# A change to a kernel

A Trainium2 kernel in raw Bass. Each change is traced through the code before it is run; then its result is given, and at the end why.

## The inputs

The reference program's inputs, by name, type and shape:

~~~text
dense_ctx: float32 [512, 16]
ids: int32 [512, 39]
tbl_0: float32 [1250, 16]
tbl_1: float32 [1000, 16]
tbl_2: float32 [125000, 16]
tbl_3: float32 [1250, 16]
tbl_4: float32 [1250, 16]
tbl_5: float32 [125000, 16]
tbl_6: float32 [125000, 16]
tbl_7: float32 [125000, 16]
tbl_8: float32 [125000, 16]
tbl_9: float32 [1250, 16]
tbl_10: float32 [1250, 16]
tbl_11: float32 [12500, 16]
tbl_12: float32 [12500, 16]
tbl_13: float32 [1000, 16]
tbl_14: float32 [1000, 16]
tbl_15: float32 [12500, 16]
tbl_16: float32 [1250, 16]
tbl_17: float32 [1250, 16]
tbl_18: float32 [12500, 16]
tbl_19: float32 [12500, 16]
tbl_20: float32 [12500, 16]
tbl_21: float32 [1250, 16]
tbl_22: float32 [12500, 16]
tbl_23: float32 [125000, 16]
tbl_24: float32 [125000, 16]
tbl_25: float32 [1250, 16]
tbl_26: float32 [125000, 16]
tbl_27: float32 [1250, 16]
tbl_28: float32 [12500, 16]
tbl_29: float32 [1000, 16]
tbl_30: float32 [125000, 16]
tbl_31: float32 [125000, 16]
tbl_32: float32 [12500, 16]
tbl_33: float32 [1000, 16]
tbl_34: float32 [125000, 16]
tbl_35: float32 [1000, 16]
tbl_36: float32 [1250, 16]
tbl_37: float32 [1250, 16]
tbl_38: float32 [12500, 16]
W_top1: float32 [272, 512]
b_top1: float32 [512]
W_top2: float32 [512, 256]
b_top2: float32 [256]
W_top3: float32 [256, 1]
L0_rec_w0: float32 [39, 39, 128]
L0_rec_w1: float32 [39, 64, 128]
L0_rec_w2: float32 [39, 64, 128]
L0_rec_b0: float32 [128]
L0_rec_b1: float32 [128]
L0_rec_b2: float32 [128]
~~~

## The kernel

This version passes the check below.

~~~python
import numpy as np
import concourse.bass as bass
from concourse import mybir
from contextlib import ExitStack
B, F, D = 512, 39, 16
SIZES = [1250, 1000, 125000, 1250, 1250, 125000, 125000, 125000, 125000, 1250, 1250, 12500, 12500,
         1000, 1000, 12500, 1250, 1250, 12500, 12500, 12500, 1250, 12500, 125000, 125000, 1250,
         125000, 1250, 12500, 1000, 125000, 125000, 12500, 1000, 125000, 1000, 1250, 1250, 12500]
S, HALF = 128, 64
BC = 32
N = BC * D
C = B // BC
GP, GB = 128, 10
FULL, PART = 120, 6
assert FULL * GB + (GP - FULL) * PART == F * BC and PART <= GB
T1 = -(-F // 2)
COPIES = 3
ROWS = COPIES * F
assert HALF - 1 + 2 * T1 - 1 < ROWS
T0 = 7
TURNED = 5
ANCHORS = [(0, 32, 12), (32, 2, 44), (34, 30, 14), (HALF, 9, 5), (73, 6, 6), (79, F, 1), (118, 10, 31)]
def row_of(e, t):
    return T1 + (t + TURNED) % (T1 - 1) if e else t
def field_of(p, t):
    return (p % HALF + row_of(p // HALF, t)) % F
def anchor_of(p):
    first, _, row = next(a for a in reversed(ANCHORS) if a[0] <= p)
    return (row + p - first) % F
def pairs_of_layer0():
    found = {}
    for t in range(T0):
        for p in range(S if t < T0 - 1 else HALF):
            pair = frozenset((anchor_of(p), field_of(p, t)))
            found.setdefault(pair, (p, t))
    assert len(found) == F * (F + 1) // 2
    return found
PARTS = [(0, 4), (4, 8), (8, 14), (14, T1)]
FIRST_PARTS = [(0, 2), (2, 4), (4, T0), (T0, 10), (10, 14), (14, 17), (17, T1)]
assert all(row_of(1, end - 1) - row_of(1, first) == end - 1 - first for first, end in PARTS)
def parts_new(index, parts):
    layer, t, n = BODY[index][:3]
    if index in PAIRED:
        n += BODY[index + 1][2]
    before = {u for i in range(STARTS[layer], index) for u in range(BODY[i][1], BODY[i][1] + BODY[i][2])}
    return [q for q, (first, end) in enumerate(parts)
            if before.isdisjoint(range(first, end)) and not set(range(t, t + n)).isdisjoint(range(first, end))]
DENSE = 16
H1, H2 = 512, 256
WHOLE, LOW_DVE, LOW_POOL = "whole", "low part by VectorE", "low part by GpSimd"
STACKED = "whole, its second tile split and stacked"
ALONE = "one tile of 64 partitions, split and stacked"
LETTER = {"w": WHOLE, "d": LOW_DVE, "p": LOW_POOL, "h": STACKED, "s": ALONE}
KINDS = {1: "wpwpwppwdh", 0: "wsdw", 2: "wwpwpdpwph"}
def groups_of(layer, tiles, partitions):
    found, t = [], 0
    for letter in KINDS[layer]:
        if letter == "s":
            found.append((layer, tiles - 1, 1, partitions[-1:], ALONE))
            tiles -= 1
            continue
        n = min(2, tiles - t)
        found.append((layer, t, n, partitions[t:t + n], LETTER[letter]))
        t += n
    assert t == tiles
    return found
L1_GROUPS = groups_of(1, T1, [S] * (T1 - 1) + [HALF])
L0_GROUPS = groups_of(0, T0, [S] * (T0 - 1) + [HALF])
L2_GROUPS = groups_of(2, T1, [S] * (T1 - 1) + [HALF])
BODY = L1_GROUPS + L0_GROUPS + L2_GROUPS
N1, N0 = len(L1_GROUPS), len(L0_GROUPS)
LAYER0 = range(N1, N1 + N0)
SPLIT = [i for i, g in enumerate(BODY) if g[4] in (LOW_DVE, LOW_POOL)]
STACKS = [i for i, g in enumerate(BODY) if g[4] in (STACKED, ALONE)]
STARTS = {1: 0, 0: N1, 2: N1 + N0}
ENDS = {1: N1 - 1, 0: N1 + N0 - 1, 2: len(BODY) - 1}
RINGED = [i for i, g in enumerate(BODY) if g[4] != LOW_DVE]
RING = 8
PART_RING = 3
TURN = -(-len(RINGED) // RING) * RING
PART_TURN = -(-len(SPLIT) // PART_RING) * PART_RING
WHOLES = [i for i, g in enumerate(BODY) if g[4] in (WHOLE, STACKED)]
WEIGHT_ORDER = [*LAYER0, *range(N1), *range(N1 + N0, len(BODY))]
PAIRED = [0,2]
assert all(RINGED.index(i) % 2 == 0 and RINGED.index(i + 1) == RINGED.index(i) + 1 for i in PAIRED)
assert all(BODY[i][:1] == BODY[i + 1][:1] and BODY[i][3] == BODY[i + 1][3] for i in PAIRED)
GATHERS = {1: 1, 6: 9}
assert sum(GATHERS.values()) == GB
LOW_LAG = 1
LATE = (LOW_DVE, STACKED, ALONE)
COUNTED = {
    "all": lambda g: True,
    "split": lambda g: g[4] in (LOW_DVE, LOW_POOL),
    "stacked": lambda g: g[4] in (STACKED, ALONE),
    LOW_DVE: lambda g: g[4] == LOW_DVE,
    LOW_POOL: lambda g: g[4] == LOW_POOL,
}
def count(what, c, index):
    counts = COUNTED[what]
    in_layer0 = sum(counts(BODY[i]) for i in LAYER0)
    here = sum(counts(g) for g in BODY[:index + 1])
    if isinstance(c, int) and c == -1:
        return here - sum(counts(g) for g in L1_GROUPS)
    if isinstance(c, int) and c == C - 1 and index >= N1 + N0:
        here -= in_layer0
    return c * sum(counts(g) for g in BODY) + (in_layer0 + here)
def before_in_slot(c, position, ring, turn, members):
    back = 0
    while True:
        position -= ring
        if position < 0:
            position, back = position + turn, back + 1
        if position >= len(members):
            continue
        index = members[position]
        if isinstance(c, int):
            if c - back < -1:
                return None
            if c - back == -1 and index not in LAYER0:
                continue
            if c - back == C - 1 and index in LAYER0:
                continue
        return c - back, index
def dlrm_cin_kernel(nc, ids, base, tables, dense, w0a, w0b, b0, bx0, w1, b1, bx1, w2, b2,
                    wt1, bt1, wt2, bt2, wt3, out):
    fp32, fp32r, i32 = mybir.dt.float32, mybir.dt.float32r, mybir.dt.int32
    ALU, ACT, AX = mybir.AluOpType, mybir.ActivationFunctionType, mybir.AxisListType
    RELU = ACT.Relu
    ctx = ExitStack()
    with ctx:
        def sb(name, shape, dt=fp32):
            return ctx.enter_context(nc.sbuf_tensor(name, shape, dt))
        def bank(name):
            return ctx.enter_context(nc.psum_tensor(name, [128, N], fp32))
        def sem(name):
            return ctx.enter_context(nc.semaphore(name))
        x0_rows = nc.dram_tensor("x0_rows", [C, ROWS, N], fp32, kind="Internal")
        ids_sb = sb("ids_sb", [GP, C * GB], i32)
        base_sb = sb("base_sb", [GP, GB], i32)
        rows_sb = sb("rows_sb", [GP, C * GB], i32)
        gathered = sb("gathered", [GP, 2, GB * D])
        x0_same = sb("x0_same", [128, N])
        x0_rep = sb("x0_rep", [128, 2 * T1, N])
        products = sb("products", [128, RING, 2, N])
        high = sb("high", [128, PART_RING, 2, N], fp32r)
        low = sb("low", [128, PART_RING, 2, N], fp32r)
        stacks = sb("stacks", [128, len(STACKS), N], fp32r)
        w_whole = sb("w_whole", [128, len(WHOLES), 2, S])
        w_stack_high = sb("w_stack_high", [128, len(STACKS), S], fp32r)
        w_stack_low = sb("w_stack_low", [S, len(STACKS), S], fp32r)
        w_high = sb("w_high", [128, len(SPLIT), 2, S], fp32r)
        w_low = sb("w_low", [128, len(SPLIT), 2, S], fp32r)
        b0_sb, bx0_sb = sb("b0_sb", [128, 1]), sb("bx0_sb", [128, 1])
        b1_sb, bx1_sb = sb("b1_sb", [128, 1]), sb("bx1_sb", [128, 1])
        b2_sb = sb("b2_sb", [128, 1])
        direct01 = sb("direct01", [128, N])
        direct2 = sb("direct2", [128, N])
        logit01 = sb("logit01", [128, B])
        logit2 = sb("logit2", [128, B])
        bt1_sb = sb("bt1_sb", [128, H1 // 128])
        bt2_sb = sb("bt2_sb", [128, H2 // 128])
        def staged(first, p, tiles):
            flat = x0_rep[0:p, T1:2 * T1, :].rearrange("p t n -> p (t n)")
            return flat[:, first * S:(first + tiles) * S].rearrange("p (t s) -> p t s", s=S)
        w0a_sb, w0b_sb, w0_sb = staged(0, S, T0), staged(T0, S, T0), staged(2 * T0, S, T0)
        w1_sb, w2_sb = staged(3 * T0, 128, T1), staged(3 * T0 + T1, 128, T1)
        w_sb = [w0_sb, w1_sb, w2_sb]
        wt1_sb = x0_rep[:, 0:2, 0:H1]
        wt1d_sb = x0_rep[0:DENSE, 2, 0:H1]
        dense_sb = x0_rep[0:DENSE, 3, 0:B]
        wt2_sb = x0_rep[:, 4:8, 0:H2]
        wt3_sb = x0_rep[:, 8, 0:H2 // 128]
        hidden1 = products[:, 0:2, :, :].rearrange("p a b n -> p (a b) n")
        hidden2 = products[:, 2, :, :]
        y_sb = products[0:1, 3, 0, :]
        z = [bank("z0"), bank("z1"), bank("z2")]
        xk = [bank("xk0"), bank("xk1")]
        x0_bank = bank("x0_bank")
        d_products = ctx.enter_context(nc.psum_tensor("d_products", [128, 2, N], fp32))
        z_hidden1 = [x0_bank, z[0], xk[0], z[1]]
        z_hidden2 = [d_products[:, 0, :], d_products[:, 1, :]]
        z_y = xk[1]
        ids_loaded = sem("ids_loaded")
        rows_made = sem("rows_made")
        gather_done = [sem("gather_done0"), sem("gather_done1")]
        x0_written = sem("x0_written")
        w0_loaded = sem("w0_loaded")
        w0_added = sem("w0_added")
        w1_loaded = sem("w1_loaded")
        w2_loaded = sem("w2_loaded")
        w_rounded = sem("w_rounded")
        w_copied = sem("w_copied")
        biases_loaded = sem("biases_loaded")
        x0_ready = sem("x0_ready")
        top_loaded = sem("top_loaded")
        same_loaded = sem("same_loaded")
        first_loaded = [sem(f"first_loaded{q}") for q in range(len(FIRST_PARTS))]
        rep_loaded = [sem(f"rep_loaded{q}") for q in range(len(PARTS))]
        made = sem("made")
        rounded = sem("rounded")
        low_by = {LOW_DVE: sem("low_by_dve"), LOW_POOL: sem("low_by_pool")}
        stack_rounded, stack_low = sem("stack_rounded"), sem("stack_low")
        w_stack_rounded, w_stack_made = sem("w_stack_rounded"), sem("w_stack_made")
        used = sem("used")
        xk0_ready, xk1_ready = sem("xk0_ready"), sem("xk1_ready")
        direct0_ready, direct1_ready = sem("direct0_ready"), sem("direct1_ready")
        direct2_ready = sem("direct2_ready")
        logit01_ready, logit2_ready = sem("logit01_ready"), sem("logit2_ready")
        hidden1_done, hidden1_ready = sem("hidden1_done"), sem("hidden1_ready")
        hidden2_done, hidden2_ready = sem("hidden2_done"), sem("hidden2_ready")
        y_done, y_ready = sem("y_done"), sem("y_ready")
        stored = sem("stored")
        def write_x0(engine, c):
            engine.wait_ge(gather_done[c % 2], 16 * GB * (c // 2 + 1))
            for first, n, entries in ((0, FULL, GB), (FULL, GP - FULL, PART)):
                row = first * GB * D // N
                dst = x0_rows[bass.ds(c, 1), row:row + 1, :]
                dst = bass.AP(dst.tensor, dst.offset + first * GB * D % N,
                              [[entries * D, n], [F * N, COPIES], [1, entries * D]])
                src = gathered[first:first + n, c % 2, 0:entries * D]
                engine.dma_start(dst, src.unsqueeze(1).broadcast_to([n, COPIES, entries * D])) \
                    .then_inc(x0_written, 16)
        def load_same(engine, c, runs=ANCHORS):
            for p, n, row in runs:
                src = x0_rows[bass.ds(c, 1), row:row + 1, 0:N]
                src = bass.AP(src.tensor, src.offset, [[N, n], [1, N]])
                engine.dma_start(x0_same[p:p + n, :], src).then_inc(same_loaded, 16)
        def load_replicated(engine, c, e, part, loaded):
            first, end = part
            src = x0_rows[bass.ds(c, 1), row_of(e, first):row_of(e, first) + 1, :]
            src = bass.AP(src.tensor, src.offset, [[N, HALF], [1, (end - first) * N]])
            dst = x0_rep[e * HALF:(e + 1) * HALF, c % 2 * T1 + first:c % 2 * T1 + end, :]
            engine.dma_start(dst.rearrange("p t n -> p (t n)"), src).then_inc(loaded, 16)
        def part_slot(index):
            return SPLIT.index(index) % PART_RING
        def product(index, p, n):
            if index in RINGED:
                return products[0:p, RINGED.index(index) % RING, 0:n, :]
            return d_products[0:p, 0:n, :]
        def wait_slot(engine, c, index):
            if index not in RINGED:
                earlier = count(LOW_DVE, c, index) - 1
                if not (isinstance(earlier, int) and earlier == 0):
                    engine.wait_ge(low_by[LOW_DVE], earlier)
                return
            before = before_in_slot(c, RINGED.index(index), RING, TURN, RINGED)
            if before:
                kind = BODY[before[1]][4]
                if kind == LOW_POOL:
                    engine.wait_ge(low_by[kind], count(kind, *before))
                else:
                    engine.wait_ge(used, count("all", *before))
        def wait_part_slot(engine, c, index):
            before = before_in_slot(c, SPLIT.index(index), PART_RING, PART_TURN, SPLIT)
            if before:
                engine.wait_ge(used, count("all", *before))
        def low_part(engine, ops, c, index):
            _, _, n, (p, *_), kind = BODY[index]
            wait_part_slot(engine, c, index)
            engine.wait_ge(rounded, count("split", c, index))
            slot = part_slot(index)
            ops.tensor_tensor(low[0:p, slot, 0:n, :], product(index, p, n),
                              high[0:p, slot, 0:n, :].bitcast(fp32), ALU.subtract).then_inc(low_by[kind], 1)
        block = ctx.enter_context(nc.Block())
        WRITES = 2
        HELD = 5
        @block.sync
        def _(sp):
            sp.dma_start(ids_sb[:, :], ids).then_inc(ids_loaded, 16)
            sp.dma_start(w0a_sb, w0a).then_inc(w0_loaded, 16)
            sp.dma_start(w0b_sb, w0b).then_inc(w0_loaded, 16)
            write_x0(sp, 0)
            sp.wait_ge(x0_written, 16 * WRITES)
            load_same(sp, 0, ANCHORS[0::2])
            load_replicated(sp, 0, 0, FIRST_PARTS[0], first_loaded[0])
            for q in range(1, len(FIRST_PARTS)):
                if q == HELD:
                    sp.wait_ge(first_loaded[q - 2], 32)
                for e in range(2):
                    load_replicated(sp, 0, e, FIRST_PARTS[q], first_loaded[q])
            sp.wait_ge(x0_written, 16 * WRITES * 2)
            sp.wait_ge(x0_ready, 1)
            load_same(sp, 1)
            sp.wait_ge(w_copied, len(WHOLES) + len(SPLIT))
            sp.wait_ge(w_stack_made, len(STACKS))
            for q, part in enumerate(PARTS):
                for e in range(2):
                    load_replicated(sp, 1, e, part, rep_loaded[q])
            sp.wait_ge(made, count("all", -1, N1 + N0 - 1))
            for c in range(2, C):
                write_x0(sp, c)
                sp.wait_ge(x0_written, 16 * WRITES * (c + 1))
                sp.wait_ge(x0_ready, c)
                load_same(sp, c)
                for q, part in enumerate(PARTS):
                    sp.wait_ge(rep_loaded[q], 32 * (c - 1))
                    sp.wait_ge(made, count("all", c - 2, N1 + N0 + (part[1] - 1) // 2))
                    for e in range(2):
                        load_replicated(sp, c, e, part, rep_loaded[q])
            sp.wait_ge(made, count("all", C - 2, len(BODY) - 1))
            sp.dma_start(dense_sb, dense).then_inc(top_loaded, 16)
            sp.dma_start(wt1_sb, wt1[0:256, :].rearrange("(t p) m -> p t m", p=128)).then_inc(top_loaded, 16)
            sp.dma_start(wt1d_sb, wt1[256:256 + DENSE, :]).then_inc(top_loaded, 16)
            sp.dma_start(wt2_sb, wt2.rearrange("(t p) m -> p t m", p=128)).then_inc(top_loaded, 16)
            sp.dma_start(wt3_sb, wt3).then_inc(top_loaded, 16)
            sp.wait_ge(y_ready, 1)
            sp.dma_start(out.rearrange("b a -> a b"), y_sb).then_inc(stored, 16)
            sp.wait_ge(stored, 16)
        @block.gpsimd
        def _(pool):
            def gather(c, j):
                row = rows_sb[:, c * GB + j:c * GB + j + 1]
                pool.indirect_dma_start(out=gathered[:, c % 2, j * D:(j + 1) * D], out_offset=None, in_=tables,
                                        in_offset=bass.IndirectOffsetOnAxis(ap=row, axis=0)) \
                    .then_inc(gather_done[c % 2], 16)
            def body(c):
                sent = 0
                for index in range(len(BODY)):
                    if BODY[index][4] == LOW_POOL and not (c == C - 1 and index in LAYER0):
                        low_part(pool, nc.gpsimd, c, index)
                    if index in GATHERS and c + 2 < C:
                        if sent == 0:
                            pool.wait_ge(x0_written, 16 * WRITES * (c + 1))
                        for j in range(sent, sent + GATHERS[index]):
                            gather(c + 2, j)
                        sent += GATHERS[index]
            pool.wait_ge(ids_loaded, 32)
            nc.gpsimd.tensor_tensor(rows_sb[:, :].rearrange("p (c j) -> p c j", j=GB),
                                    ids_sb[:, :].rearrange("p (c j) -> p c j", j=GB),
                                    base_sb[:, :].unsqueeze(1).broadcast_to([GP, C, GB]),
                                    ALU.add).then_inc(rows_made, 1)
            pool.wait_ge(rows_made, 1)
            for c in range(2):
                for j in range(GB):
                    gather(c, j)
            for index in LAYER0:
                if BODY[index][4] == LOW_POOL:
                    low_part(pool, nc.gpsimd, -1, index)
            for c in range(C):
                body(c)
        @block.vector
        def _(dve):
            def paired(c, index):
                return index in PAIRED and not (isinstance(c, int) and c == 0)
            def multiply(c, index):
                layer, t, n, (p, *_), _ = BODY[index]
                pair = paired(c, index)
                slots = product(index, p, n)
                if pair:
                    n += BODY[index + 1][2]
                    slot = RINGED.index(index) % RING
                    slots = products[0:p, slot:slot + 2, :, :].rearrange("p a b n -> p (a b) n")
                if layer == 0:
                    half = (c + 1) % 2
                    row = x0_bank[0:p, :]
                else:
                    half = c % 2
                    row = xk[layer - 1][0:p, :]
                rep = x0_rep[0:p, bass.ds(half * T1 + t, n), 0:N]
                nc.vector.tensor_tensor(slots, rep, row.unsqueeze(1).broadcast_to([p, n, N]),
                                        ALU.mult).then_inc(made, 1 + pair)
            def logits01(c):
                dve.wait_ge(direct1_ready, c + 1)
                nc.vector.tensor_reduce(logit01[:, bass.ds(c * BC, BC)],
                                        direct01[:, :].rearrange("s (b d) -> s b d", d=D),
                                        axis=AX.X, op=ALU.add).then_inc(logit01_ready, 1)
            def logits2(c):
                dve.wait_ge(direct2_ready, c + 1)
                nc.vector.tensor_reduce(logit2[:, bass.ds(c * BC, BC)],
                                        direct2[:, :].rearrange("s (b d) -> s b d", d=D),
                                        axis=AX.X, op=ALU.add).then_inc(logit2_ready, 1)
            def make_low(c, index):
                index %= len(BODY)
                if index in STACKS:
                    dve.wait_ge(stack_rounded, count("stacked", c, index))
                    at = STACKS.index(index)
                    nc.vector.tensor_tensor(stacks[HALF:128, at, :], product(index, HALF, BODY[index][2])[:, BODY[index][2] - 1, :],
                                            stacks[0:HALF, at, :].bitcast(fp32), ALU.subtract).then_inc(stack_low, 1)
                else:
                    low_part(dve, nc.vector, c, index)
            def wait_first(index):
                for q in parts_new(index, FIRST_PARTS):
                    dve.wait_ge(first_loaded[q], 32)
            def body(c, indices):
                late = []
                if not (isinstance(c, int) and c < 1):
                    late = [(c - 1, i - len(BODY)) for i in range(len(BODY) - LOW_LAG, len(BODY))
                            if BODY[i][4] in LATE]
                for index in indices:
                    layer, t, n, _, kind = BODY[index]
                    if layer == 1:
                        if index == STARTS[1]:
                            dve.wait_ge(xk0_ready, c + 1)
                        if isinstance(c, int) and c == 0:
                            wait_first(index)
                        else:
                            for q in parts_new(index, PARTS):
                                dve.wait_ge(rep_loaded[q], 32 * c)
                    if layer == 0:
                        if index == STARTS[0]:
                            dve.wait_ge(x0_ready, c + 2)
                        if isinstance(c, int) and c == -1:
                            wait_first(index)
                        else:
                            for q in parts_new(index, PARTS):
                                dve.wait_ge(rep_loaded[q], 32 * (c + 1))
                    if index == STARTS[2]:
                        while late:
                            make_low(*late.pop(0))
                        dve.wait_ge(xk1_ready, c + 1)
                    if kind == LOW_DVE:
                        while late:
                            make_low(*late.pop(0))
                    if not paired(c, index - 1):
                        wait_slot(dve, c, index)
                        if paired(c, index):
                            wait_slot(dve, c, index + 1)
                        multiply(c, index)
                    if kind in LATE:
                        late.append((c, index))
                    while late and late[0][1] <= index - LOW_LAG:
                        make_low(*late.pop(0))
                    if index == 8 and not (isinstance(c, int) and c == 0):
                        logits2(c - 1)
                    if index == N1 + N0 + 3:
                        logits01(c)
                if isinstance(c, int) and c in (-1, C - 1):
                    while late:
                        make_low(*late.pop(0))
            everything = range(len(BODY))
            dve.wait_ge(w0_loaded, 32)
            nc.vector.tensor_tensor(w0_sb, w0a_sb, w0b_sb, ALU.add).then_inc(w0_added, 1)
            dve.wait_ge(w0_added, 1)
            for n_taken, index in enumerate(WEIGHT_ORDER):
                layer, t, n, (p, *_), kind = BODY[index]
                if index == 0:
                    dve.wait_ge(gather_done[0], 16 * GB)
                    dve.wait_ge(w1_loaded, 16)
                if index == N1 + N0:
                    dve.wait_ge(w2_loaded, 16)
                if index in WHOLES:
                    nc.vector.tensor_copy(w_whole[0:p, WHOLES.index(index), 0:n, :],
                                          w_sb[layer][0:p, t:t + n, :]).then_inc(w_copied, 1)
                elif index in SPLIT:
                    at = SPLIT.index(index)
                    dve.wait_ge(w_rounded, sum(i in SPLIT for i in WEIGHT_ORDER[:n_taken + 1]))
                    nc.vector.tensor_tensor(w_low[0:p, at, 0:n, :], w_sb[layer][0:p, t:t + n, :],
                                            w_high[0:p, at, 0:n, :].bitcast(fp32),
                                            ALU.subtract).then_inc(w_copied, 1)
            for at, index in enumerate(STACKS):
                layer, t = BODY[index][:2]
                dve.wait_ge(w_stack_rounded, at + 1)
                nc.vector.tensor_tensor(w_stack_low[:, at, :], w_sb[layer][:, t + BODY[index][2] - 1, :],
                                        w_stack_high[:, at, :].bitcast(fp32), ALU.subtract) \
                    .then_inc(w_stack_made, 1)
            body(-1, LAYER0)
            body(0, everything)
            with dve.Fori(1, C - 1) as c:
                body(c, everything)
            body(C - 1, [i for i in everything if i not in LAYER0])
            logits2(C - 1)
        @block.tensor
        def _(pe):
            def contract(c, index):
                layer, t, n, partitions, kind = BODY[index]
                out = z[layer][:, :]
                first, last = index == STARTS[layer], index == ENDS[layer]
                if kind in (STACKED, ALONE):
                    stack = STACKS.index(index)
                    if kind == STACKED:
                        pe.wait_ge(made, count("all", c, index))
                        nc.tensor.matmul(out, w_whole[:, WHOLES.index(index), 0, :], product(index, 128, 1)[:, 0, :],
                                         start=False, stop=False)
                    pe.wait_ge(stack_low, count("stacked", c, index))
                    nc.tensor.matmul(out, w_stack_high[:, stack, :], stacks[:, stack, :], start=first, stop=False)
                    mm = nc.tensor.matmul(out, w_stack_low[:, stack, :], stacks[:, stack, :],
                                          start=False, stop=last)
                elif kind == WHOLE:
                    at = WHOLES.index(index)
                    pe.wait_ge(made, count("all", c, index))
                    for i, p in enumerate(partitions):
                        mm = nc.tensor.matmul(out, w_whole[0:p, at, i, :], product(index, p, n)[:, i, :],
                                              start=(first and i == 0), stop=(last and i == n - 1))
                else:
                    at, part = SPLIT.index(index), part_slot(index)
                    pe.wait_ge(rounded, count("split", c, index))
                    for i, p in enumerate(partitions):
                        nc.tensor.matmul(out, w_high[0:p, at, i, :], high[0:p, part, i, :],
                                         start=(first and i == 0), stop=False)
                        nc.tensor.matmul(out, w_low[0:p, at, i, :], high[0:p, part, i, :], start=False, stop=False)
                    pe.wait_ge(low_by[kind], count(kind, c, index))
                    for i, p in enumerate(partitions):
                        mm = nc.tensor.matmul(out, w_high[0:p, at, i, :], low[0:p, part, i, :],
                                              start=False, stop=(last and i == n - 1))
                mm.then_inc(used, 1)
            def body(c, indices):
                first = isinstance(c, int) and c == 0
                for index in indices:
                    if index == STARTS[0] and not (isinstance(c, int) and c < 0):
                        pe.wait_ge(direct0_ready, c + 1)
                    if index == STARTS[1] and not first:
                        pe.wait_ge(direct1_ready, c)
                    if index == STARTS[2] and not first:
                        pe.wait_ge(direct2_ready, c)
                    contract(c, index)
            everything = range(len(BODY))
            pe.wait_ge(w_copied, len(WHOLES) + len(SPLIT))
            pe.wait_ge(w_stack_made, len(STACKS))
            body(-1, LAYER0)
            body(0, everything)
            with pe.Fori(1, C - 1) as c:
                body(c, everything)
            body(C - 1, range(N1))
            def add_logits(m, source, logits, cols, stop=False):
                return nc.tensor.matmul(z_hidden1[m][:, cols], wt1_sb[:, source, m * 128:(m + 1) * 128],
                                        logits[:, cols], start=False, stop=stop)
            before_last, of_last = slice(0, B - BC), slice(B - BC, B)
            pe.wait_ge(top_loaded, 16 * 5)
            pe.wait_ge(direct0_ready, C)
            pe.wait_ge(logit01_ready, C - 1)
            pe.wait_ge(logit2_ready, C - 1)
            for m in range(H1 // 128):
                if z_hidden1[m] is z[1]:
                    pe.wait_ge(direct1_ready, C)
                nc.tensor.matmul(z_hidden1[m][:, :], wt1d_sb[:, m * 128:(m + 1) * 128], dense_sb,
                                 start=True, stop=False)
                add_logits(m, 0, logit01, before_last)
                add_logits(m, 1, logit2, before_last)
            body(C - 1, range(N1 + N0, len(BODY)))
            pe.wait_ge(logit01_ready, C)
            for m in range(H1 // 128):
                add_logits(m, 0, logit01, of_last)
            pe.wait_ge(logit2_ready, C)
            for m in range(H1 // 128):
                add_logits(m, 1, logit2, of_last, stop=True).then_inc(hidden1_done, 1)
            for k in range(H1 // 128):
                pe.wait_ge(hidden1_ready, k + 1)
                for m in range(H2 // 128):
                    mm = nc.tensor.matmul(z_hidden2[m], wt2_sb[:, k, m * 128:(m + 1) * 128], hidden1[:, k, :],
                                          start=(k == 0), stop=(k == H1 // 128 - 1))
                    if k == H1 // 128 - 1:
                        mm.then_inc(hidden2_done, 1)
            for k in range(H2 // 128):
                pe.wait_ge(hidden2_ready, k + 1)
                mm = nc.tensor.matmul(z_y[0:1, :], wt3_sb[:, k:k + 1], hidden2[:, k, :],
                                      start=(k == 0), stop=(k == H2 // 128 - 1))
            mm.then_inc(y_done, 1)
        @block.scalar
        def _(act):
            act.dma_start(base_sb[:, :], base).then_inc(ids_loaded, 16)
            act.dma_start(b0_sb[:, :], b0).then_inc(biases_loaded, 16)
            act.dma_start(bx0_sb[:, :], bx0).then_inc(biases_loaded, 16)
            act.dma_start(b1_sb[:, :], b1).then_inc(biases_loaded, 16)
            act.dma_start(bx1_sb[:, :], bx1).then_inc(biases_loaded, 16)
            act.dma_start(b2_sb[:, :], b2).then_inc(biases_loaded, 16)
            for staging, w, loaded in ((w1_sb, w1, w1_loaded), (w2_sb, w2, w2_loaded)):
                act.dma_start(staging, w).then_inc(loaded, 16)
            act.dma_start(bt1_sb[:, :], bt1).then_inc(biases_loaded, 16)
            act.dma_start(bt2_sb[:, :], bt2).then_inc(biases_loaded, 16)
            def relu(out, in_, bias):
                return nc.scalar.activation(out, in_, RELU, bias=bias)
            def round_high(c, index):
                _, _, n, (p, *_), _ = BODY[index]
                if index in STACKS:
                    at = STACKS.index(index)
                    if not (isinstance(c, int) and c == (-1 if index in LAYER0 else 0)):
                        act.wait_ge(used, count("all", c - 1, index))
                    act.wait_ge(made, count("all", c, index))
                    nc.scalar.activation(stacks[0:HALF, at, :], product(index, HALF, n)[:, n - 1, :],
                                         ACT.Copy).then_inc(stack_rounded, 1)
                    return
                slot = part_slot(index)
                wait_part_slot(act, c, index)
                act.wait_ge(made, count("all", c, index))
                nc.scalar.activation(high[0:p, slot, 0:n, :], product(index, p, n),
                                     ACT.Copy).then_inc(rounded, 1)
            def copy_same(c):
                act.wait_ge(same_loaded, 16 * len(ANCHORS) * (c + 1))
                if not (isinstance(c, int) and c == 0):
                    act.wait_ge(made, count("all", c - 2, N1 + N0 - 1))
                nc.scalar.activation(x0_bank[:, :], x0_same[:, :], ACT.Copy).then_inc(x0_ready, 1)
            def after_layer0(c):
                act.wait_ge(used, count("all", c, N1 + N0 - 1))
                relu(xk[0][HALF:S, :], z[0][HALF:S, :], bx0_sb[HALF:S, :])
                relu(xk[0][0:HALF, :], z[0][HALF:S, :], bx0_sb[HALF:S, :]).then_inc(xk0_ready, 1)
                if not (isinstance(c, int) and c < 0):
                    act.wait_ge(logit01_ready, c + 1)
                relu(direct01[0:HALF, :], z[0][0:HALF, :], b0_sb[0:HALF, :]).then_inc(direct0_ready, 1)
            def after_layer1(c):
                act.wait_ge(used, count("all", c, N1 - 1))
                relu(xk[1][0:HALF, :], z[1][0:HALF, :], bx1_sb[0:HALF, :])
                relu(xk[1][HALF:S, :], z[1][0:HALF, :], bx1_sb[0:HALF, :]).then_inc(xk1_ready, 1)
                relu(direct01[HALF:S, :], z[1][HALF:S, :], b1_sb[HALF:S, :]).then_inc(direct1_ready, 1)
            def after_layer2(c, first=False):
                act.wait_ge(used, count("all", c, len(BODY) - 1))
                if not first:
                    act.wait_ge(logit2_ready, c)
                relu(direct2[:, :], z[2][:, :], b2_sb[:, :]).then_inc(direct2_ready, 1)
            def body(c):
                first, last = isinstance(c, int) and c == 0, isinstance(c, int) and c == C - 1
                for index in range(len(BODY)):
                    if index == 2 and not last:
                        copy_same(c + 1)
                    if index == 3 and not first:
                        after_layer2(c - 1, first=isinstance(c, int) and c == 1)
                    if index == N1 + 3:
                        after_layer1(c)
                    if index == N1 + N0 + 3 and not last:
                        after_layer0(c)
                    if index in SPLIT + STACKS and not (last and index in LAYER0):
                        round_high(c, index)
            for n_taken, index in enumerate(WEIGHT_ORDER):
                layer, t, n, (p, *_), kind = BODY[index]
                if index == N1:
                    act.wait_ge(w0_added, 1)
                if index == 0:
                    act.wait_ge(w1_loaded, 16)
                if index == N1 + N0:
                    act.wait_ge(w2_loaded, 16)
                if index in STACKS:
                    nc.scalar.activation(w_stack_high[:, STACKS.index(index), :], w_sb[layer][:, t + n - 1, :],
                                         ACT.Copy).then_inc(w_stack_rounded, 1)
                if index in SPLIT:
                    nc.scalar.activation(w_high[0:p, SPLIT.index(index), 0:n, :],
                                         w_sb[layer][0:p, t:t + n, :], ACT.Copy).then_inc(w_rounded, 1)
            act.wait_ge(biases_loaded, 16 * 7)
            act.wait_ge(x0_written, 16 * WRITES)
            load_same(act, 0, ANCHORS[1::2])
            load_replicated(act, 0, 1, FIRST_PARTS[0], first_loaded[0])
            copy_same(0)
            for index in LAYER0:
                if index in SPLIT + STACKS:
                    round_high(-1, index)
            write_x0(act, 1)
            after_layer0(-1)
            body(0)
            body(1)
            with act.Fori(2, C - 2) as c:
                body(c)
            body(C - 2)
            body(C - 1)
            after_layer2(C - 1)
            for m in range(H1 // 128):
                act.wait_ge(hidden1_done, m + 1)
                relu(hidden1[:, m, :], z_hidden1[m][:, :], bt1_sb[:, m:m + 1]).then_inc(hidden1_ready, 1)
            for m in range(H2 // 128):
                act.wait_ge(hidden2_done, m + 1)
                relu(hidden2[:, m, :], z_hidden2[m], bt2_sb[:, m:m + 1]).then_inc(hidden2_ready, 1)
            act.wait_ge(y_done, 1)
            nc.scalar.activation(y_sb, z_y[0:1, :], ACT.Copy).then_inc(y_ready, 1)
def kernel(**inputs):
    import numpy as _np
    import concourse.bacc as _bacc
    from concourse import mybir as _mybir
    from concourse.bass_utils import run_bass_kernel_spmd as _run
    a = {k: _np.asarray(v) for k, v in inputs.items()}
    p, j = _np.arange(GP)[:, None], _np.arange(GB)[None, :]
    entry = _np.where(p < FULL, p * GB + j, FULL * GB + (p - FULL) * PART + _np.minimum(j, PART - 1))
    field, batch = entry // BC, entry % BC
    ids = a["ids"][_np.arange(C)[None, :, None] * BC + batch[:, None, :], field[:, None, :]].reshape(GP, C * GB)
    starts = _np.concatenate([[0], _np.cumsum(SIZES)[:-1]]).astype(_np.int32)
    base = starts[field]
    tables = _np.concatenate([a[f"tbl_{f}"] for f in range(F)], axis=0)
    at0a, at0b = _np.full((S, T0), F * F), _np.full((S, T0), F * F)
    for p, t in pairs_of_layer0().values():
        x, y = anchor_of(p), field_of(p, t)
        at0a[p, t] = x * F + y
        if x != y:
            at0b[p, t] = y * F + x
    at0a[HALF:, T0 - 1], at0b[HALF:, T0 - 1] = at0a[:HALF, T0 - 1], at0b[:HALF, T0 - 1]
    p, t = _np.arange(S)[:, None], _np.arange(T1)[None, :]
    p = _np.where((p >= HALF) & (t == T1 - 1), p - HALF, p)
    fields = _np.array([[field_of(a, b) for b in range(T1)] for a in range(S)])
    at1 = fields[p, t] * HALF + p % HALF
    order = _np.concatenate([_np.arange(HALF, S), _np.arange(HALF)])
    w0 = _np.concatenate([a["L0_rec_w0"].reshape(F * F, S), _np.zeros((1, S), _np.float32)])[:, order]
    b0, b1 = a["L0_rec_b0"][order], a["L0_rec_b1"]
    arrays = {
        "ids": ids, "base": base, "tables": tables, "dense": a["dense_ctx"].T,
        "w0a": w0[at0a], "w0b": w0[at0b],
        "b0": b0.reshape(S, 1), "bx0": _np.tile(b0[HALF:], 2).reshape(S, 1),
        "w1": a["L0_rec_w1"].reshape(F * HALF, S)[at1], "b1": b1.reshape(S, 1), "bx1": _np.tile(b1[:HALF], 2).reshape(S, 1),
        "w2": a["L0_rec_w2"].reshape(F * HALF, S)[at1], "b2": a["L0_rec_b2"].reshape(S, 1),
        "wt1": a["W_top1"], "bt1": a["b_top1"].reshape(H1 // 128, 128).T,
        "wt2": a["W_top2"], "bt2": a["b_top2"].reshape(H2 // 128, 128).T,
        "wt3": a["W_top3"].reshape(H2 // 128, 128).T,
    }
    nc = _bacc.Bacc("TRN2", target_bir_lowering=False, num_devices=1)
    sent, args = {}, []
    for name, v in arrays.items():
        v = _np.ascontiguousarray(v)
        sent[f"in_{name}"] = v
        args.append(nc.dram_tensor(f"in_{name}", v.shape, _mybir.dt.from_np(v.dtype), kind="ExternalInput").ap())
    args.append(nc.dram_tensor("out_y", (B, 1), _mybir.dt.float32, kind="ExternalOutput").ap())
    dlrm_cin_kernel(nc, *args)
    return _run(nc, [sent], core_ids=[0]).results[0]["out_y"]
~~~

## The check

Each version is built for the chip and then run in the instruction-level simulator with its race detector on. The run must end, and the outputs must be finite and agree with the reference within bounds. A version can fail by a data race, a semaphore race, a deadlock, NaN or inf, wrong values, a read of memory that it has not written, or a refusal by the build. The simulator fills memory that was never written with NaN and refuses most reads of bytes that still belong to an earlier tile. The race detector takes semaphore waits and drains, with what follows from them, as order. Queue order serves between TensorE's matmuls and transposes, except in the row-tile case below; on another engine it does not order a compute instruction's write after an earlier compute instruction's read, whatever the distance. It also counts as data races, when nothing orders them, two engines on one PSUM bank and 32-partition quadrant, reads included; two matmuls from different row tiles of one tiling mode into one bank and quadrant; and two Pool instructions in which different Q7 cores both read or both write the same 16 partitions, the cores being counted from each operand's start partition. A wait on an engine's compute instruction covers its earlier compute instructions. Most reads of SBUF or PSUM bytes last written under another tensor's name are refused, padding included.

## Change 1, to the kernel above

~~~diff
--- before.py
+++ after.py
@@ -36,8 +36,9 @@
     assert len(found) == F * (F + 1) // 2
     return found
 PARTS = [(0, 4), (4, 8), (8, 14), (14, T1)]
-FIRST_PARTS = [(0, 2), (2, 4), (4, T0), (T0, 10), (10, 14), (14, 17), (17, T1)]
-assert all(row_of(1, end - 1) - row_of(1, first) == end - 1 - first for first, end in PARTS)
+FIRST_PARTS = [(4, 6), (0, 4), (6, 10), (10, 14), (14, 17), (17, T1)]
+SELECTED = [0, 1, 6, 2, 3]
+assert all(row_of(1, end - 1) - row_of(1, first) == end - 1 - first for first, end in PARTS + FIRST_PARTS)
 def parts_new(index, parts):
     layer, t, n = BODY[index][:3]
     if index in PAIRED:
@@ -87,6 +88,9 @@
 GATHERS = {1: 1, 6: 9}
 assert sum(GATHERS.values()) == GB
 LOW_LAG = 1
+SEL_SLOT = 0
+assert all(RINGED.index(i) % RING != SEL_SLOT for i in LAYER0 if i in RINGED)
+WARM = min(WHOLES.index(i) for i in LAYER0 if i in WHOLES)
 LATE = (LOW_DVE, STACKED, ALONE)
 COUNTED = {
     "all": lambda g: True,
@@ -122,7 +126,7 @@
                 continue
         return c - back, index
 def dlrm_cin_kernel(nc, ids, base, tables, dense, w0a, w0b, b0, bx0, w1, b1, bx1, w2, b2,
-                    wt1, bt1, wt2, bt2, wt3, out):
+                    wt1, bt1, wt2, bt2, wt3, sel, out):
     fp32, fp32r, i32 = mybir.dt.float32, mybir.dt.float32r, mybir.dt.int32
     ALU, ACT, AX = mybir.AluOpType, mybir.ActivationFunctionType, mybir.AxisListType
     RELU = ACT.Relu
@@ -170,11 +174,14 @@
         dense_sb = x0_rep[0:DENSE, 3, 0:B]
         wt2_sb = x0_rep[:, 4:8, 0:H2]
         wt3_sb = x0_rep[:, 8, 0:H2 // 128]
+        selector = products[:, SEL_SLOT, :, :].rearrange("p a n -> p (a n)")[:, 0:len(SELECTED) * S] \
+            .rearrange("p (t s) -> p t s", s=S)
         hidden1 = products[:, 0:2, :, :].rearrange("p a b n -> p (a b) n")
         hidden2 = products[:, 2, :, :]
         y_sb = products[0:1, 3, 0, :]
         z = [bank("z0"), bank("z1"), bank("z2")]
         xk = [bank("xk0"), bank("xk1")]
+        selected_in = [z[1], z[2], xk[0], xk[1]]
         x0_bank = bank("x0_bank")
         d_products = ctx.enter_context(nc.psum_tensor("d_products", [128, 2, N], fp32))
         z_hidden1 = [x0_bank, z[0], xk[0], z[1]]
@@ -191,6 +198,8 @@
         w_rounded = sem("w_rounded")
         w_copied = sem("w_copied")
         biases_loaded = sem("biases_loaded")
+        sel_loaded = sem("sel_loaded")
+        selected = sem("selected")
         x0_ready = sem("x0_ready")
         top_loaded = sem("top_loaded")
         same_loaded = sem("same_loaded")
@@ -263,7 +272,8 @@
                               high[0:p, slot, 0:n, :].bitcast(fp32), ALU.subtract).then_inc(low_by[kind], 1)
         block = ctx.enter_context(nc.Block())
         WRITES = 2
-        HELD = 5
+        HELD = 3
+        WRITTEN_AFTER = 4
         @block.sync
         def _(sp):
             sp.dma_start(ids_sb[:, :], ids).then_inc(ids_loaded, 16)
@@ -274,12 +284,15 @@
             load_same(sp, 0, ANCHORS[0::2])
             load_replicated(sp, 0, 0, FIRST_PARTS[0], first_loaded[0])
             for q in range(1, len(FIRST_PARTS)):
-                if q == HELD:
+                if q >= HELD:
                     sp.wait_ge(first_loaded[q - 2], 32)
                 for e in range(2):
                     load_replicated(sp, 0, e, FIRST_PARTS[q], first_loaded[q])
+                if q == WRITTEN_AFTER:
+                    write_x0(sp, 1)
             sp.wait_ge(x0_written, 16 * WRITES * 2)
             sp.wait_ge(x0_ready, 1)
+            sp.wait_ge(made, count("all", -1, N1 + N0 - 1))
             load_same(sp, 1)
             sp.wait_ge(w_copied, len(WHOLES) + len(SPLIT))
             sp.wait_ge(w_stack_made, len(STACKS))
@@ -359,6 +372,15 @@
                 rep = x0_rep[0:p, bass.ds(half * T1 + t, n), 0:N]
                 nc.vector.tensor_tensor(slots, rep, row.unsqueeze(1).broadcast_to([p, n, N]),
                                         ALU.mult).then_inc(made, 1 + pair)
+            def multiply_selected(index):
+                _, t, n, (p, *_), _ = BODY[index]
+                out = product(index, p, n)
+                for i in range(n):
+                    at = SELECTED.index(t + i)
+                    dve.wait_ge(selected, at + 1)
+                    done = nc.vector.tensor_tensor(out[0:p, i, :], selected_in[at % len(selected_in)][0:p, :],
+                                                   x0_same[0:p, :], ALU.mult)
+                done.then_inc(made, 1)
             def logits01(c):
                 dve.wait_ge(direct1_ready, c + 1)
                 nc.vector.tensor_reduce(logit01[:, bass.ds(c * BC, BC)],
@@ -400,7 +422,8 @@
                         if index == STARTS[0]:
                             dve.wait_ge(x0_ready, c + 2)
                         if isinstance(c, int) and c == -1:
-                            wait_first(index)
+                            if t not in SELECTED:
+                                dve.wait_ge(first_loaded[0], 32)
                         else:
                             for q in parts_new(index, PARTS):
                                 dve.wait_ge(rep_loaded[q], 32 * (c + 1))
@@ -415,7 +438,10 @@
                         wait_slot(dve, c, index)
                         if paired(c, index):
                             wait_slot(dve, c, index + 1)
-                        multiply(c, index)
+                        if isinstance(c, int) and c == -1 and t in SELECTED:
+                            multiply_selected(index)
+                        else:
+                            multiply(c, index)
                     if kind in LATE:
                         late.append((c, index))
                     while late and late[0][1] <= index - LOW_LAG:
@@ -503,10 +529,29 @@
                     if index == STARTS[2] and not first:
                         pe.wait_ge(direct2_ready, c)
                     contract(c, index)
+            def keep_busy(times):
+                for _ in range(times):
+                    nc.tensor.matmul(z[2][:, :], w_whole[:, WARM, 0, :],
+                                     w_whole[:, WARM:WARM + 2, :, :].rearrange("p w t s -> p (w t s)"), start=True, stop=True)
+            def select(at):
+                nc.tensor.matmul(selected_in[at % len(selected_in)][:, :], selector[:, at, :], x0_same[:, :],
+                                 start=True, stop=True).then_inc(selected, 1)
             everything = range(len(BODY))
+            pe.wait_ge(w_copied, sum(i in WHOLES or i in SPLIT for i in LAYER0))
+            pe.wait_ge(gather_done[0], 16 * GB)
+            keep_busy(3)
+            pe.wait_ge(sel_loaded, 16)
+            pe.wait_ge(same_loaded, 16 * len(ANCHORS))
+            for at in range(len(selected_in)):
+                select(at)
             pe.wait_ge(w_copied, len(WHOLES) + len(SPLIT))
             pe.wait_ge(w_stack_made, len(STACKS))
-            body(-1, LAYER0)
+            body(-1, LAYER0[:1])
+            for at in range(len(selected_in), len(SELECTED)):
+                pe.wait_ge(made, count("all", -1, N1))
+                select(at)
+            body(-1, LAYER0[1:])
+            keep_busy(3)
             body(0, everything)
             with pe.Fori(1, C - 1) as c:
                 body(c, everything)
@@ -555,6 +600,7 @@
             act.dma_start(b2_sb[:, :], b2).then_inc(biases_loaded, 16)
             for staging, w, loaded in ((w1_sb, w1, w1_loaded), (w2_sb, w2, w2_loaded)):
                 act.dma_start(staging, w).then_inc(loaded, 16)
+            act.dma_start(selector, sel).then_inc(sel_loaded, 16)
             act.dma_start(bt1_sb[:, :], bt1).then_inc(biases_loaded, 16)
             act.dma_start(bt2_sb[:, :], bt2).then_inc(biases_loaded, 16)
             def relu(out, in_, bias):
@@ -631,7 +677,6 @@
             for index in LAYER0:
                 if index in SPLIT + STACKS:
                     round_high(-1, index)
-            write_x0(act, 1)
             after_layer0(-1)
             body(0)
             body(1)
@@ -685,6 +730,11 @@
         "wt2": a["W_top2"], "bt2": a["b_top2"].reshape(H2 // 128, 128).T,
         "wt3": a["W_top3"].reshape(H2 // 128, 128).T,
     }
+    sel = _np.zeros((S, len(SELECTED), S), _np.float32)
+    for at, t in enumerate(SELECTED):
+        for p in range(S):
+            sel[next(q for q in range(S) if anchor_of(q) == field_of(p, t)), at, p] = 1
+    arrays["sel"] = sel
     nc = _bacc.Bacc("TRN2", target_bir_lowering=False, num_devices=1)
     sent, args = {}, []
     for name, v in arrays.items():
~~~

### Trace

1. The hunks in order.
- FIRST_PARTS becomes six parts, SELECTED = [0,1,6,2,3], and the row assertion is widened.
- SEL_SLOT and WARM are constants with one assertion.
- `sel` is a new argument. `selector` is a view of products slot 0, and `selected_in` is z1, z2, xk0, xk1.
- There are two new semaphores, `sel_loaded` and `selected`.
- sp: HELD becomes 3 with `q >= HELD`, write_x0(1) moves here from act, and a `made` wait is added before load_same(1).
- VectorE: `multiply_selected` serves c = -1.
- TensorE: `keep_busy` and `select` are added, and the layer 0 body is divided.
- ScalarE: the selector DMA is added and write_x0(act, 1) removed.
- Host: the one-hot `sel` array is built.

2. Groups. KINDS[0] = "wsdw" with 7 tiles gives index 10 = tiles 0,1 WHOLE; 11 = tile 6 ALONE, 64 partitions; 12 = tiles 2,3 LOW_DVE; 13 = tiles 4,5 WHOLE. N1 = 10 and layer 2 is 14..23. RINGED skips 8, 12 and 19, so 10, 11 and 13 stand at positions 9, 10, 11, slots 1, 2, 3. Slot 0 is free in layer 0 and the assertion holds. The selector needs 5*128 = 640 of the slot's 1024 floats.

3. Row assertion. row_of(1,t) = 20 + (t+5)%19. Parts give (4,6): 29,30; (0,4): 25..28; (6,10): 31..34; (10,14): 35..38; (14,17): 20..22; (17,20): 23..25. All are consecutive, so each DMA reads the intended rows.

4. Does layer 1 at c = 0 still wait for every tile? parts_new with PAIRED [0,2] gives index 0 (tiles 0..3) part 1; index 1 none; index 2 (tiles 4..7) parts 0 and 2; index 3 part 2 again; index 5 part 3; index 7 part 4; index 8 (16,17) part 5; index 9 none. Each part gets two DMAs, total 32, and each tile is waited for no later than its use. At c = -1 only index 13 reads x0_rep, tiles 4:6 of half 0; t = 4 is not in SELECTED, so `dve.wait_ge(first_loaded[0], 32)` runs, covering both the sp and act halves.

5. sp flow. q = 3, 4, 5 wait on first_loaded[1], [2], [3], all issued earlier. At q = 4 write_x0(1) waits gather_done[1] >= 160, which pool's first gathers give, needing from sp only the ids load that it issued first. Could its increments meet act's `x0_written` 32? sp itself waited for 32 first, so the first two writes had completed. Pool's gather(3) waits 64, after both writes of chunk 1 have read `gathered`. load_same(1) and the half 1 loads follow the wait for 64.

6. Selector values. `sel[q, at, p] = 1` where anchor_of(q) == field_of(p,t). The anchor run (79, 39, 1) covers all 39 fields, so `next` always finds one. The anchor runs 32+2+30+9+6+39+10 = 128 fill every x0_same partition. The matmul is lhsT.T @ rhs, hence row p receives field field_of(p,t), which is what x0_rep held. Both operands are fp32, K = M = 128, N = 512, one bank. The `arrays` dict gains "sel" last, then out, matching the signature. Shapes are [128,5,128] on both sides of the DMA.

7. keep_busy. WHOLES positions: 0,2,4,7,9 take 0..4, index 10 takes 5, index 13 takes 6. WARM = 5, and `w_whole[:, 5:7]` is 2*2*128 = 512 columns, both groups being n = 2 and 128 partitions. The wait is w_copied >= 3 (10, 12, 13), and WEIGHT_ORDER begins with layer 0, so both blocks are written. The gather_done[0] wait of 160: gather(2) starts only after x0_written 32, itself after sp saw 160, so no other increments can meet it.

8. First four selects: z1, z2, xk0, xk1, after sel_loaded 16 and same_loaded 112. Could load_same(1) feed the latter? It is behind made >= 4, while made 1 already needs selected 2, after PE's wait. VectorE reads z1 at selected 1, z2 at 2, xk0[0:64] at 3, xk1 at 4, z1 again at 5. The order of SELECTED matches tiles 0,1,6,2,3. Each multiply has one PSUM input and x0_same in SBUF, respecting the Trainium skill's PSUM page, which allows a VectorE instruction at most one PSUM tensor input.

9. select(4) reuses z1. `pe.wait_ge(made, count("all", -1, N1))`: 11 - 10 = 1. made reaches 1 on the second multiply of index 10; a wait on it covers the earlier one that read z1. VectorE is then in xk0 or xk1, different banks. No collision on z1.

10. Deadlock question. VectorE at index 12 first flushes the late stack of 11, needing stack_rounded, needing act and made 2. Then tile 2 needs selected 4, and tile 3 needs 5. PE reaches select(4) after contracting index 10 (made 1, w_copied and w_stack_made, all done before VectorE's body). Index 11's PE contract comes after select(4), so no cycle. Act's copy_same(0) needs only both same loads. sp's made >= 4 (14 - 10) needs first_loaded[0], issued before. It closes.

11. x0_same overwrite by load_same(1). New readers are PE (all five selects) and VectorE (c = -1). made >= 4 comes after VectorE's reads, and VectorE waited selected 5. Act's reader is behind x0_ready 1. Ordered.

12. Selector slot overwrite. The first writer of slot 0 is index 0 at c = 0, where wait_slot finds no predecessor. Is it free of the PE read? VectorE has already passed `selected` >= 5 at index 12, and PE waited sel_loaded. This is ordered without a slot wait.

13. Banks afterwards. xk0: act writes after used 4, where PE had waited made 4, so VectorE's read and PE's select are finished. xk1 follows later. z1: body(0) index 0 waits made 5. z2: the second keep_busy comes after index 13's made 4, so tile 1's read is over; layer 2 restarts with start=True. z0's open group is in another bank from every select, so `has_written` there is untouched, consistent with the skill's per-bank zero region. The used count is unchanged, as neither helper increments it.

14. Index 12 writes d_products in two instructions, the last incrementing made to 3; act reads after made 3. Index 13 uses x0_bank, and VectorE's x0_ready >= 1 was taken at index 10. Removing write_x0 from act also removes its gather_done[1] wait; no later act line reads `gathered`.

15. Weighing. No fault was met. The riskiest access is the index 0 product overwriting the selector in slot 0 with no slot wait, closed by `dve.wait_ge(selected, at + 1)` reaching 5. Next is select(4) into z1, closed by the made wait. The forecast is a pass.

Verdict before the run: it passes the check (chance of passing: 90 in 100).

### Result

The version passed the check. It also gave the right result on a Trainium2 chip.

## Why change 1 passed

A near version failed with a data race:

~~~text
PsumBankConflict: PSUM bank conflict (core 0): Activation READ(z0) and the earlier PE WRITE(z0) both use PSUM bank 0, partitions 64-95, and nothing orders them: the earlier instruction is PE instruction #23 and engine Activation is only synchronized with PE instructions through #20.
Prior Instruction I-1908 :  PE Matmult out=[dt.float32@z0_set:[[512, 128], [1, 512]]] in=[dt.float32@w_whole_set+1280:[[3072, 128], [1, 512]], dt.float32@w_whole_set+1280:[[3072, 128], [1, 128]]] start_tensor_calc=True stop_tensor_calc=True tile_size=(128, 128) tile_position=(0, 0) 
[cut]
~~~

From that version to this one:

~~~diff
--- before.py
+++ after.py
@@ -37,7 +37,7 @@
     return found
 PARTS = [(0, 4), (4, 8), (8, 14), (14, T1)]
-FIRST_PARTS = [(4, 6), (0, 4), (6, 9), (9, 12), (12, 16), (16, T1)]
+FIRST_PARTS = [(4, 6), (0, 4), (6, 10), (10, 14), (14, 17), (17, T1)]
 SELECTED = [0, 1, 6, 2, 3]
-assert all(row_of(1, end - 1) - row_of(1, first) == end - 1 - first for first, end in PARTS)
+assert all(row_of(1, end - 1) - row_of(1, first) == end - 1 - first for first, end in PARTS + FIRST_PARTS)
 def parts_new(index, parts):
     layer, t, n = BODY[index][:3]
@@ -293,4 +293,5 @@
             sp.wait_ge(x0_written, 16 * WRITES * 2)
             sp.wait_ge(x0_ready, 1)
+            sp.wait_ge(made, count("all", -1, N1 + N0 - 1))
             load_same(sp, 1)
             sp.wait_ge(w_copied, len(WHOLES) + len(SPLIT))
@@ -531,5 +532,5 @@
             def keep_busy(times):
                 for _ in range(times):
-                    nc.tensor.matmul(z[0][:, :], w_whole[:, WARM, 0, :],
+                    nc.tensor.matmul(z[2][:, :], w_whole[:, WARM, 0, :],
                                      w_whole[:, WARM:WARM + 2, :, :].rearrange("p w t s -> p (w t s)"), start=True, stop=True)
             def select(at):
~~~

The place most easily broken is the second `keep_busy(3)`, which TensorE issues right after `body(-1, LAYER0[1:])`. At that point `after_layer0(-1)` on ScalarE needs only `used` >= 4 (indices 10 to 13) before it reads z[0], and no later increment stands between that wait and the three dummy matmuls.

This version aims them at `z[2][:, :]`. VectorE's read of z2 for tile 1 is finished, because index 13's contraction waited for `made` 4. The next reader, `after_layer2(0)`, waits for index 23's `used` (28), which covers the dummies. Index 14 restarts the bank with `start=True`.

The near version wrote `z[0][:, :]`. Counting matmuls from 1 gives 3 dummies, 4 selects, 2 for index 10, 1 select, 2 for index 11, 6 for index 12 and 2 for index 13. That makes 20, then dummies 21 to 23. The message says the same: PE #23 is a write of z0 whose operands start at `w_whole_set+1280` (5 × 256, WARM = 5), and Activation is synchronized only through #20. Partitions 64-95 fit `z[0][HALF:S, :]`. Besides the conflict, the dummy product could replace the layer 0 result.

The deciding rule, that two engines may not be on one bank and quadrant unordered, stands in the message and on the Trainium skill's PSUM page.

The trace in hindsight. The forecast was right. Step 13 carries the case: it places the second `keep_busy` in z2 behind `made` 4 and restarts layer 2 with `start=True`. It is incomplete there. It compares z0 only with the selects, not the dummies with ScalarE's z0 read, and does not name `after_layer2`'s wait on `used`. Step 15 ranks other accesses as the riskiest.

One step is false. Step 10 says "made 1, w_copied and w_stack_made, all done before VectorE's body"; `made` reaches 1 inside `body(-1, LAYER0)`, at index 10's second multiply, after `selected` 2. The no-cycle finding stands, since those selects come before.

The pass settles for the simulator the doubts about slot 0, `select(4)` into z1 and the one-hot values.

To carry over. When dummy matmuls are added behind a layer's last counted matmul, check who reads their target bank after a wait that ends at that count, because the dummies raise no semaphore of their own.
